# A change to a kernel

A Trainium2 kernel in raw Bass. Each change is traced through the code before it is run; then its result is given, and at the end why.

## The inputs

From the reference program:

~~~python
kernel_name = 'mk_cond_resid_d2_seqx_r4_56b5e0'
_drawn_inputs = setup_inputs
def setup_inputs(seed: int=0):
    np.random.seed(seed)
    _w = jnp.asarray
    def _rec_inputs():
        import jax
        import jax.numpy as jnp
        _rk = jax.random.key(seed)
        x = -0.000125 + 0.9999 * jax.random.normal(jax.random.fold_in(_rk, 1), (128, 64, 512), jnp.float32)
        _lenS = 64 - jax.random.randint(jax.random.fold_in(_rk, 7), (128,), 0, max(1, 64 // 4) + 1, jnp.int32)
        _lenS2 = 64 - jax.random.randint(jax.random.fold_in(_rk, 8), (128,), 0, max(1, 64 // 4) + 1, jnp.int32)
        cond_2048 = 0.000782532 + 0.100527 * jax.random.normal(jax.random.fold_in(_rk, 11), (128, 512), jnp.float32)
        return (x, cond_2048)
    x, cond_2048 = _rec_inputs()
    def _L0_cond_setup():
        import jax, jax.numpy as jnp
        import numpy as np
        key = jax.random.key(seed)
        k1, k2, k3 = jax.random.split(key, 3)
        B, L, D, K = (4, 1024, 512, 4)
        x = jax.random.normal(k1, (B, L, D), dtype=jnp.float32)
        w = jax.random.normal(k2, (K, 1, D), dtype=jnp.float32) * 0.1
        b = jax.random.normal(k3, (D,), dtype=jnp.float32) * 0.1
        return {'x': x, 'w': w, 'b': b}
    _L0_cond_all = _L0_cond_setup()
    _L0_cond_in = {k: v for k, v in _L0_cond_all.items() if k in ('b',)}
    del _L0_cond_all
    def _L1_cond_setup():
        import jax, jax.numpy as jnp
        import numpy as np
        B, T, D = (16, 128, 512)
        key = jax.random.key(seed)
        k0, k1, k2, k3 = jax.random.split(key, 4)
        scale = 1.0 / np.sqrt(D)
        return {'initial_state': jax.random.normal(k0, (B, D), jnp.float32), 'inputs': jax.random.normal(k1, (B, T, D), jnp.float32), 'W_ih': jax.random.normal(k2, (D, 3 * D), jnp.float32) * scale, 'W_hh': jax.random.normal(k3, (D, 3 * D), jnp.float32) * scale, 'b_ih': jnp.zeros((3 * D,), jnp.float32), 'b_hh': jnp.zeros((3 * D,), jnp.float32)}
    _L1_cond_all = _L1_cond_setup()
    _L1_cond_in = {k: v for k, v in _L1_cond_all.items() if k in ('W_ih', 'W_hh', 'b_ih', 'b_hh')}
    del _L1_cond_all
    return {'x': x, 'cond_2048': cond_2048, 'L0_cond_b': _L0_cond_in['b'], 'L1_cond_W_ih': _L1_cond_in['W_ih'], 'L1_cond_W_hh': _L1_cond_in['W_hh'], 'L1_cond_b_ih': _L1_cond_in['b_ih'], 'L1_cond_b_hh': _L1_cond_in['b_hh']}
def setup_inputs(seed=0):
    import zlib
    import numpy as np
    out = dict(_drawn_inputs(seed))
    spreads = {'L1_cond_b_ih': (0.0, 0.1), 'L1_cond_b_hh': (0.0, 0.272)}
    factors = {}
    for name, (base, spread) in spreads.items():
        noise = np.random.default_rng([zlib.crc32(name.encode()), seed]).standard_normal(out[name].shape)
        drawn = base * np.exp(spread * noise) if base else spread * noise
        out[name] = jnp.asarray(drawn.astype(out[name].dtype))
    for name, factor in factors.items():
        out[name] = (out[name] * factor).astype(out[name].dtype)
    return out
~~~

## The kernel

This version passes the check below. Parts that the changes do not touch are left out, as marked.

~~~python
from contextlib import ExitStack
import concourse.bass as bass
from concourse import mybir
P = 128
F32 = mybir.dt.float32
F32R = mybir.dt.float32r
ALU = mybir.AluOpType
ACT = mybir.ActivationFunctionType
KW = 4
BANK = 512
RING = 4
EARLY = 16
POINTS = 10
BULK_FIRST, BULK_LAST = 1, 13
def conv_residual_gru(
    nc: bass.Bass,
    x: bass.AP,
    taps: bass.AP,
    conv_b: bass.AP,
    w_ih: bass.AP,
    w_hh: bass.AP,
    b_ih: bass.AP,
    b_hh: bass.AP,
    out: bass.AP,
):
    B, T, D = x.shape
    K = taps.shape[0]
    NG = w_ih.shape[1]
    assert B == P and 2 * T == P and NG == 3 * D and D == 4 * P == BANK and K == 2 * T and taps.shape[1] == D
    KB = D // P
    R, Z, N = 0, D, 2 * D
    C0 = P // EARLY
    G0 = D // C0
    NB0 = G0 * P // BANK
    QUARTERS = 4
    PAIRS = D // 2
    NBANK = PAIRS // 2
    BLOCK = 4
    NBLOCK = PAIRS // BLOCK
    HL_RING, T_RING = 3, 4
    UNIT = 32
    NUNIT = PAIRS // UNIT
    STAGE = 16
    LATE = T - EARLY
    QUAD = 32
    QUADS = P // QUAD
    def in_order(tile):
        return tile[:, :].rearrange("b (k q r) -> b q k r", k=KB, r=QUAD)
    def gate_in_order(tile):
        return tile[:, :].rearrange("b (q k r) -> b q k r", k=KB, r=QUAD)
    def place_of(ch):
        return ch // QUAD % KB * P + ch // P * QUAD + ch % QUAD
    xres = nc.dram_tensor("xres", [T, D, B], F32, kind="Internal").ap()
    tap_pad = nc.dram_tensor("tap_pad", [2 * EARLY, D], F32, kind="Internal").ap()
    kernel_parts = nc.dram_tensor("kernel_parts", [D, 2, P], F32, kind="Internal").ap()
    top = [2048]
    def place(name, cols, dtype=F32, parts=P):
        t = nc.alloc_sbuf_tensor_at(name, [parts, cols], dtype, offset=top[0])
        top[0] += cols * KW
        return t
    hi, lo, raw, w_at = [], [], [], {}
    for name in ("ih", "hh"):
        w_at[name] = top[0]
# ... lines 64 to 66 left out
        top[0] = lo_at
        raw.append(place(f"w_{name}_raw", KB * NG))
    x_at = top[0]
    x_unit = [place(f"x_unit{n}", B * UNIT) for n in range(2)]
    toep_at = top[0]
    toep_span = place("toep_span", G0 * P, F32R)
    toep_end = top[0]
    TOEP = 2 * BLOCK * P
    toep = [toep_span[:, n * TOEP:(n + 1) * TOEP] for n in range(T_RING)]
    top[0] = toep_at + T_RING * TOEP * KW
    parts = [place(f"x_parts{n}", BLOCK * 2 * B, F32R) for n in range(HL_RING)]
    tmp = [place(f"tmp{n}", 2 * B) for n in range(2)]
    stage = [place(f"stage{n}", STAGE * B) for n in range(2)]
# ... lines 80 to 85 left out
    xT = [xT0, xT1, xT2, xT3]
# ... lines 87 to 90 left out
    bias_early = place("bias_early", G0)
    ident = place("ident", P)
    bias_d = place("bias_d", KB)
    assert top[0] <= nc.SBUF_PARTITION_SIZE_BYTES - 64
    top[0] = x_at
    x_early = place("x_early", B * G0)
    assert top[0] <= toep_at
    top[0] = toep_end
    toep_early = toep_span[:, :].bitcast(F32)
    quarter = [None] * QUARTERS
    for n in reversed(range(QUARTERS)):
        quarter[n] = place(f"early_result{n}", G0 // QUARTERS * B)
    assert top[0] <= gru_end
    top[0] = w_at["hh"]
    k_full = place("k_full", KB * P)
    k_parts = place("k_parts", KB * 2 * P, F32R)
    x_row, h0 = place("x_row", D), place("h0", D)
    x_row_by_k = place("x_row_by_k", D)
    tap_rows = place("tap_rows", D, parts=EARLY)
    tap_zeros = place("tap_zeros", D, parts=EARLY)
    lag0_row = place("lag0_row", 8, parts=EARLY)
    bias_tmp = place("bias_tmp", N)
    assert top[0] <= w_at["hh"] + KB * NG * KW
    ctx = ExitStack()
    with ctx:
        bank = [ctx.enter_context(nc.psum_tensor(f"bank{n}", [P, BANK], F32)) for n in range(8)]
        ps_r, ps_z, ps_in, ps_hn, ps_hT = bank[:5]
        conv_bank = bank[5:]
        ps_x0 = bank[7]
        def sem(name):
            return ctx.enter_context(nc.semaphore(name))
        ident_set = sem("ident_set")
        toep_zeroed = sem("toep_zeroed")
        toep_cleared = sem("toep_cleared")
        tap_rows_loaded = sem("tap_rows_loaded")
        lag0_row_set = sem("lag0_row_set")
        tap_zeros_set = sem("tap_zeros_set")
        tap_rows_ready = sem("tap_rows_ready")
        tap_pad_stored = sem("tap_pad_stored")
        h0_by_k_ready = sem("h0_by_k_ready")
        x_row_by_k_ready = sem("x_row_by_k_ready")
        k_zeroed = sem("k_zeroed")
        h0_loaded = sem("h0_loaded")
        x_row_loaded = sem("x_row_loaded")
        x_row_done = sem("x_row_done")
        x_early_loaded = sem("x_early_loaded")
        toep_early_loaded = sem("toep_early_loaded")
        bias_loaded = sem("bias_loaded")
        conv_bias_loaded = sem("conv_bias_loaded")
        bias_rz_ready = sem("bias_rz_ready")
# ... lines 141 to 147 left out
        w_hi_ready = sem("w_hi_ready")
# ... lines 149 to 153 left out
        early_stored = [sem(f"early_stored{n}") for n in range(QUARTERS)]
# ... lines 155 to 162 left out
        xT_loaded = [sem(f"xT_loaded{n}") for n in range(RING)]
# ... lines 164 to 184 left out
        ROUNDS = T // RING
        PEELED = EARLY // RING
        assert BULK_LAST < EARLY and (BULK_LAST - BULK_FIRST + 1) * POINTS >= NBANK
        def rounds(eng, body):
            for i in range(PEELED):
                for u in range(RING):
                    body(i, u)
            with eng.Fori(PEELED, ROUNDS - 1) as i:
                for u in range(RING):
                    body(i, u)
            for u in range(RING):
                body(ROUNDS - 1, u)
        def last(i, u):
            return not isinstance(i, bass.RuntimeValue) and i == ROUNDS - 1 and u == RING - 1
        def bulk_bank(t, point):
            if isinstance(t, int) and BULK_FIRST <= t <= BULK_LAST:
                m = (t - BULK_FIRST) * POINTS + point
                return m if m < NBANK else None
            return None
        def split_block(t, point):
            m = bulk_bank(t, point)
            if m is None or m % 2 or m // 2 + 2 >= NBLOCK:
                return None
            return m // 2 + 2
        GATES = ((R, Z, N), (R, N, Z))
        W_PARTS = [(w, k, g) for w in range(2) for g in GATES[w] for k in range(KB)]
        def w_cols(k, g):
            return slice(k * NG + g, k * NG + g + D)
        def on_pool(w, k, g):
            return k == KB - 1
        def number(w, k, g):
            before = W_PARTS[:W_PARTS.index((w, k, g)) + 1]
            return sum(on_pool(*part) == on_pool(w, k, g) for part in before)
        def low_weights(eng, w, k, g):
            cols = w_cols(k, g)
            return eng.tensor_tensor(lo[w][:, cols], raw[w][:, cols], hi[w][:, cols].bitcast(F32), ALU.subtract)
        def x_block(j):
            c0 = j % (UNIT // BLOCK) * BLOCK
            unit = j // (UNIT // BLOCK) % 2
            return x_unit[unit][:, :].rearrange("p (b g) -> p g b", g=UNIT)[:, c0:c0 + BLOCK, :]
        def part_block(j, low):
            return parts[j % HL_RING][:, :].rearrange("p (g l b) -> p g l b", l=2, b=B)[:, :, low, :]
        block = ctx.enter_context(nc.Block())
        @block.sync
        def _(sp):
            sp.dma_start(h0[:, :], taps).then_inc(h0_loaded, 16)
            sp.dma_start(tap_rows[:, :], taps[K - EARLY:K, :]).then_inc(tap_rows_loaded, 16)
            sp.dma_start(x_row[:, :], x[:, 0, :]).then_inc(x_row_loaded, 16)
            for c in range(C0):
                sp.dma_start(
                    x_early[c * EARLY:(c + 1) * EARLY, :].rearrange("s (b g) -> s b g", g=G0),
                    x[:, 0:EARLY, c * G0:(c + 1) * G0].rearrange("b s g -> s b g"),
                ).then_inc(x_early_loaded, 16)
            sp.wait_ge(toep_zeroed, 2)
            sp.wait_ge(tap_pad_stored, 16 * 2)
            for c in range(C0):
                first = tap_pad[:, c * G0:(c + 1) * G0]
                sp.dma_start(
                    toep_early[c * EARLY:(c + 1) * EARLY, c * EARLY * G0:(c + 1) * EARLY * G0].rearrange(
                        "s (u g) -> s u g", g=G0),
                    bass.AP(first.tensor, first.offset, [[D, EARLY], [D, EARLY], [1, G0]]),
                ).then_inc(toep_early_loaded, 16)
            def load_weights(w, matrix):
                for g in GATES[w]:
                    for q4 in range(QUADS):
                        sp.dma_start(
                            raw[w][q4 * QUAD:(q4 + 1) * QUAD, :].rearrange("r (k n) -> r k n", k=KB)[:, :, g:g + D],
                            matrix[q4 * P:(q4 + 1) * P, g:g + D].rearrange("(k r) n -> r k n", r=QUAD),
                        ).then_inc(raw_loaded[w][g // D], 16)
            load_weights(0, w_ih)
            for tile, source in ((bias_rz, b_ih[0:N]), (bias_tmp, b_hh[0:N]),
                                 (bias_in, b_ih[N:NG]), (bias_hn, b_hh[N:NG])):
                sp.dma_start(tile[:, :], source.partition_broadcast(P)).then_inc(bias_loaded, 16)
            load_weights(1, w_hh)
            for n in range(QUARTERS):
                sp.wait_ge(early_evicted, (n + 1) * NB0 // QUARTERS)
                per = G0 // QUARTERS
                for c in range(C0):
                    e = place_of(c * G0 + n * per)
                    sp.dma_start(xres[LATE:T, e:e + per, :].rearrange("u g b -> u (g b)"),
                                 quarter[n][c * EARLY:(c + 1) * EARLY, :]).then_inc(early_stored[n], 16)
            def load_xT(u, back):
                sp.dma_start(
                    xT[u][:, :].rearrange("p (k b) -> p k b", b=B),
                    xres[bass.ds(back, 1), :, :].rearrange("o (k p) b -> p (o k) b", p=P),
                ).then_inc(xT_loaded[u], 16)
            def load_x_quarter(unit, b4):
                for c in range(2):
                    ch = unit * 2 * UNIT + c * UNIT
                    bs = slice(b4 * B // 4, (b4 + 1) * B // 4)
                    sp.dma_start(
                        x_unit[unit % 2][c * T:(c + 1) * T, :].rearrange("s (b g) -> s b g", g=UNIT)[:, bs],
                        x[bs, :, ch:ch + UNIT].rearrange("b s g -> s b g"),
                    ).then_inc(x_unit_loaded[unit % 2], 16)
            def load_toep(j):
                unit, g = j * BLOCK // UNIT, j * BLOCK % UNIT
                for c in range(2):
                    ch = unit * 2 * UNIT + c * UNIT + g
                    first = kernel_parts[ch:ch + BLOCK, :, 0:T]
                    source = bass.AP(first.tensor, first.offset, [[1, T], [P, 2 * BLOCK], [1, T]])
                    sp.dma_start(
                        toep[j % T_RING][c * T:(c + 1) * T].bitcast(F32).rearrange(
                            "s (n e) -> s n e", e=P)[:, :, c * T:(c + 1) * T],
                        source,
                    ).then_inc(toep_loaded[j % T_RING], 16)
            def store_stage(n):
                unit, g = n * STAGE // UNIT, n * STAGE % UNIT
                sp.wait_ge(stage_ready, (n + 1) * STAGE // 2)
                for c in range(2):
                    e = place_of(unit * 2 * UNIT + c * UNIT + g)
                    sp.dma_start(xres[0:LATE, e:e + STAGE, :].rearrange("u g b -> u (g b)"),
                                 stage[n % 2][c * T:c * T + LATE, :]).then_inc(stage_stored[n % 2], 16)
            for n in range(QUARTERS):
                sp.wait_ge(early_stored[n], 16 * C0)
            load_xT(1, T - 2)
            sp.wait_ge(early_done, NB0)
            sp.wait_ge(toep_cleared, 1)
            sp.wait_ge(k_parts_stored, 16 * QUADS)
            for b4 in range(4):
                load_x_quarter(0, b4)
            for j in range(T_RING):
                load_toep(j)
            load_xT(2, T - 3)
            load_xT(3, T - 4)
            for b4 in range(4):
                load_x_quarter(1, b4)
            def bulk(t, point):
                m = bulk_bank(t, point)
                if m is None:
                    return
                if m % 2 == 0 and m >= 2 and m // 2 + 3 < NBLOCK:
                    sp.wait_ge(conv_done, m)
                    load_toep(m // 2 + 3)
                if m % 8 == 2 and m > 2:
                    store_stage(m // 8 - 1)
                unit, b4 = (m + 21) // 16, (m + 21) % 16 // 2
                if m % 2 and 2 <= unit < NUNIT and b4 < 4:
                    if b4 == 0:
                        sp.wait_ge(x_lo_ready, (unit - 1) * UNIT // BLOCK)
                    load_x_quarter(unit, b4)
            def store_out(u, t):
                for q4 in range(QUADS):
                    sp.dma_start(
                        out[:, bass.ds(t, 1), :].rearrange("(Q s) o (q e) -> q s Q (o e)", s=QUAD, e=P)[q4],
                        outZ[u % 2][q4 * QUAD:(q4 + 1) * QUAD, :].rearrange("s (Q e) -> s Q e", e=P),
                    ).then_inc(out_stored[u % 2], 16)
            def step(i, u):
                t = i * RING + u
                for point in range(POINTS):
                    bulk(t, point)
                sp.wait_ge(outZ_ready, t + 1)
                store_out(u, t)
                if isinstance(t, int):
                    if t + RING < EARLY:
                        load_xT(u, T - 1 - RING - t)
                    if t == BULK_LAST:
                        store_stage(NBANK * 2 // STAGE - 1)
                        for n in range(2):
                            sp.wait_ge(stage_stored[n], 32 * (PAIRS // STAGE // 2))
                        for late in range(EARLY, t + RING + 1):
                            load_xT(late % RING, T - 1 - late)
# ... lines 346 to 350 left out
            for n in range(2):
                sp.wait_ge(out_stored[n], 16 * QUADS * T // 2)
        @block.gpsimd
        def _(pool):
            nc.gpsimd.memset(ident[:, :], 0.0).then_inc(ident_set, 1)
            pool.wait_ge(ident_set, 1)
            nc.gpsimd.affine_select(out=ident[:, :], in_=ident[:, :], compare_op=ALU.not_equal, fill=1.0, base=0,
                                    pattern=[[-1, P]], channel_multiplier=1).then_inc(ident_set, 1)
            nc.gpsimd.memset(lag0_row[:, :], 0.0).then_inc(lag0_row_set, 1)
            pool.wait_ge(lag0_row_set, 1)
            nc.gpsimd.affine_select(out=lag0_row[:, :], in_=lag0_row[:, :], compare_op=ALU.not_equal, fill=1.0,
                                    base=1 - EARLY, pattern=[[0, 8]], channel_multiplier=1).then_inc(lag0_row_set, 1)
            nc.gpsimd.memset(tap_zeros[:, :], 0.0).then_inc(tap_zeros_set, 1)
            nc.gpsimd.memset(toep_early[:, 5 * G0 * P // 8:], 0.0).then_inc(toep_zeroed, 1)
            nc.gpsimd.memset(k_parts[:, :].bitcast(F32).rearrange("p (k j) -> p k j", j=P)[:, :, T:P],
                             0.0).then_inc(k_zeroed, 1)
            pool.wait_ge(bias_loaded, 16 * 4)
            nc.gpsimd.tensor_tensor(bias_rz[:, :], bias_rz[:, :], bias_tmp[:, :], ALU.add).then_inc(bias_rz_ready, 1)
            for n, (w, k, g) in enumerate(W_PARTS):
                if on_pool(w, k, g):
                    pool.wait_ge(w_hi_ready, n + 1)
                    low_weights(nc.gpsimd, w, k, g).then_inc(w_lo_pool_ready, 1)
            pool.wait_ge(early_done, NB0)
            nc.gpsimd.memset(toep_early[:, 0:T_RING * TOEP], 0.0).then_inc(toep_cleared, 1)
        @block.scalar
        def _(act):
            for q4 in range(QUADS):
                act.dma_start(bias_d[q4 * QUAD:(q4 + 1) * QUAD, :],
                              conv_b[q4 * P:(q4 + 1) * P].rearrange("(k r) -> r k", r=QUAD),
                              allow_slow_non_contiguous=True).then_inc(conv_bias_loaded, 16)
            for c in range(2):
                first = conv_b[c * UNIT:(c + 1) * UNIT]
                act.dma_start(bias_pair[c * T:(c + 1) * T, :].rearrange("s (n g) -> s n g", g=UNIT),
                              bass.AP(first.tensor, first.offset, [[0, T], [2 * UNIT, NUNIT], [1, UNIT]])
                              ).then_inc(conv_bias_loaded, 16)
            for c in range(C0):
                act.dma_start(bias_early[c * EARLY:(c + 1) * EARLY, :],
                              conv_b[c * G0:(c + 1) * G0].partition_broadcast(EARLY)).then_inc(conv_bias_loaded, 16)
            def tap_columns(tile):
                return tile[:, :].rearrange("p (k j) -> p k j", j=P)
            act.wait_ge(tap_zeros_set, 1)
            act.dma_start(tap_pad[EARLY:2 * EARLY, :], tap_zeros[:, :]).then_inc(tap_pad_stored, 16)
            act.wait_ge(tap_rows_ready, 1)
            act.dma_start(tap_pad[0:EARLY, :], tap_rows[:, :]).then_inc(tap_pad_stored, 16)
            act.wait_ge(x_row_loaded, 16)
            nc.scalar.activation(x_row_by_k[:, :].rearrange("b (k q r) -> b q k r", k=KB, r=QUAD),
                                 gate_in_order(x_row), ACT.Copy).then_inc(x_row_by_k_ready, 1)
            act.wait_ge(hT_done, 1)
            act.wait_ge(k_zeroed, 1)
            nc.scalar.activation(tap_columns(k_full)[:, :, 0:T], tap_columns(ps_hT)[:, :, T:P],
                                 ACT.Copy).then_inc(k_full_copied, 1)
            nc.scalar.activation(hT_hi[:, :], ps_hT[:, :], ACT.Copy).then_inc(hT_hi_ready, 1)
            act.wait_ge(k_full_ready, 1)
            nc.scalar.activation(k_parts[:, :].rearrange("p (k l j) -> p k l j", l=2, j=P)[:, :, 0, 0:T],
                                 tap_columns(k_full)[:, :, 0:T], ACT.Copy).then_inc(k_hi_ready, 1)
            act.wait_ge(conv_bias_loaded, 16 * (QUADS + 2 + C0))
            act.wait_ge(x_row_done, 1)
            for k in range(KB):
                nc.scalar.activation(xT[0][:, k * P:(k + 1) * P], ps_x0[:, k * P:(k + 1) * P], ACT.Identity,
                                     bias=bias_d[:, k:k + 1],
                                     scale=k_full[:, k * P + T - 1:k * P + T]).then_inc(y0_ready, 1)
            act.wait_ge(y0_ready, KB)
            nc.scalar.activation(xT_hi[:, :], xT[0][:, :], ACT.Copy).then_inc(xT_hi_ready, 1)
            act.wait_ge(k_lo_ready, 1)
            for q4 in range(QUADS):
# ... lines 416 to 418 left out
            def put_bias(psum, bias, done):
                nc.scalar.activation(psum[:, :], bias, ACT.Copy).then_inc(done, 1)
            def high_weights(which):
                for w, k, g in W_PARTS:
                    if w != which:
                        continue
                    if k == 0:
                        act.wait_ge(raw_loaded[w][g // D], 16 * QUADS)
                    cols = w_cols(k, g)
                    nc.scalar.activation(hi[w][:, cols], raw[w][:, cols], ACT.Copy).then_inc(w_hi_ready, 1)
            high_weights(0)
            act.wait_ge(bias_rz_ready, 1)
# ... lines 431 to 434 left out
            put_bias(ps_hn, bias_hn[:, :], bias_hn_put)
            act.wait_ge(y0_ready, KB)
            act.wait_ge(k_parts_stored, 16 * QUADS)
            high_weights(1)
            def split(j):
                if j is None:
                    return
                if j >= HL_RING:
                    act.wait_ge(conv_done, 2 * (j - HL_RING) + 2)
                unit = j // (UNIT // BLOCK)
                act.wait_ge(x_unit_loaded[unit % 2], 16 * 8 * (unit // 2 + 1))
                nc.scalar.activation(part_block(j, 0), x_block(j), ACT.Copy).then_inc(x_hi_ready, 1)
            def first_half(m):
                if m is None:
                    return
                act.wait_ge(conv_done, m + 1)
                if m >= 2:
                    act.wait_ge(stage_ready, m - 1)
                for pair in range(2):
                    nc.scalar.activation(tmp[m % 2][:, pair * B:(pair + 1) * B],
                                         conv_bank[m % 3][:, pair * 2 * B:pair * 2 * B + B], ACT.Identity,
                                         bias=bias_pair[:, 2 * m + pair:2 * m + pair + 1]).then_inc(tmp_ready, 1)
            def step(i, u):
                t = i * RING + u
                first_half(bulk_bank(t - 1, POINTS - 1))
                if not last(i, u):
                    act.wait_ge(xT_loaded[(u + 1) % RING], 16 * (i + 1))
                    act.wait_ge(gi_done, t + 1)
                    nc.scalar.activation(xT_hi[:, :], xT[(u + 1) % RING][:, :], ACT.Copy).then_inc(xT_hi_ready, 1)
                split(split_block(t, 0))
                first_half(bulk_bank(t, 0))
                if not isinstance(i, bass.RuntimeValue) and t == 0:
                    for n in range(QUARTERS):
                        act.wait_ge(early_stored[n], 16 * C0)
                act.wait_ge(gh_r_done, t + 1)
                nc.scalar.activation(r[:, :], ps_r[:, :], ACT.Sigmoid).then_inc(r_ready, 1)
                if not last(i, u):
# ... lines 472 to 494 left out
                if not last(i, u):
                    act.wait_ge(hT_done, t + 2)
                    nc.scalar.activation(hT_hi[:, :], ps_hT[:, :], ACT.Copy).then_inc(hT_hi_ready, 1)
                first_half(bulk_bank(t, 8))
                if not isinstance(i, bass.RuntimeValue) and t == BULK_FIRST - 1:
# ... lines 500 to 503 left out
        def _(dve):
            def low_part(lo_out, full, hi_in, hi_ready, lo_ready, count):
                dve.wait_ge(hi_ready, count)
                nc.vector.tensor_tensor(lo_out[:, :], full[:, :], hi_in[:, :].bitcast(F32),
                                        ALU.subtract).then_inc(lo_ready, 1)
            dve.wait_ge(h0_loaded, 16)
            nc.vector.tensor_copy(in_order(h), gate_in_order(h0)).then_inc(h0_by_k_ready, 1)
            dve.wait_ge(tap_rows_loaded, 16)
            dve.wait_ge(lag0_row_set, 2)
            nc.vector.tensor_scalar(tap_rows[:, :], tap_rows[:, :], lag0_row[:, 0:1], None,
                                    ALU.add).then_inc(tap_rows_ready, 1)
            nc.vector.memset(toep_early[:, 0:5 * G0 * P // 8], 0.0).then_inc(toep_zeroed, 1)
            dve.wait_ge(k_full_copied, 1)
            lag0 = k_full[:, :].rearrange("p (k j) -> p k j", j=P)[:, :, T - 1:T]
            nc.vector.tensor_scalar(lag0, lag0, 1.0, None, ALU.add).then_inc(k_full_ready, 1)
            low_part(hT_lo, ps_hT, hT_hi, hT_hi_ready, hT_lo_ready, 1)
            dve.wait_ge(k_hi_ready, 1)
            k_pair = k_parts[:, :].rearrange("p (k l j) -> p k l j", l=2, j=P)
            nc.vector.tensor_tensor(k_pair[:, :, 1, 0:T], k_full[:, :].rearrange("p (k j) -> p k j", j=P)[:, :, 0:T],
                                    k_pair[:, :, 0, 0:T].bitcast(F32), ALU.subtract).then_inc(k_lo_ready, 1)
            low_part(xT_lo, xT[0], xT_hi, xT_hi_ready, xT_lo_ready, 1)
            def early_evict(n):
                dve.wait_ge(early_done, n + 1)
                if n == 0:
                    dve.wait_ge(conv_bias_loaded, 16 * (QUADS + 2 + C0))
                per = BANK // B
                g = n * per
                at = n % (NB0 // QUARTERS) * BANK
                nc.vector.tensor_tensor(
                    quarter[n * QUARTERS // NB0][:, at:at + BANK].rearrange("p (g b) -> p g b", b=B),
                    conv_bank[n % 3][:, :].rearrange("p (g b) -> p g b", b=B),
                    bias_early[:, g:g + per].unsqueeze(2).to_broadcast([P, per, B]),
                    ALU.add).then_inc(early_evicted, 1)
            for n, (w, k, g) in enumerate(W_PARTS):
                if n < NB0:
                    early_evict(n)
                if not on_pool(w, k, g):
                    dve.wait_ge(w_hi_ready, n + 1)
                    low_weights(nc.vector, w, k, g).then_inc(w_lo_ready, 1)
            def split(j):
                if j is None:
                    return
                dve.wait_ge(x_hi_ready, j + 1)
                nc.vector.tensor_tensor(part_block(j, 1), x_block(j), part_block(j, 0).bitcast(F32),
                                        ALU.subtract).then_inc(x_lo_ready, 1)
            def second_half(m):
                if m is None:
                    return
                dve.wait_ge(tmp_ready, 2 * (m + 1))
                s = m // (STAGE // 2)
                if m % (STAGE // 2) == 0 and s >= 2:
                    dve.wait_ge(stage_stored[s % 2], 32 * (s // 2))
                at = m % (STAGE // 2) * 2 * B
                nc.vector.tensor_tensor(
# ... lines 558 to 561 left out
            def step(i, u):
# ... lines 563 to 582 left out
                nc.vector.tensor_tensor(q[:, :], z[:, :], q[:, :], ALU.mult).then_inc(z_part_ready, 1)
                dve.wait_ge(z_part_ready, t + 1)
                nc.vector.tensor_tensor(in_order(h), gate_in_order(n_gate), gate_in_order(q), ALU.add).then_inc(h_ready, 1)
                split(split_block(t, 4))
                second_half(bulk_bank(t, 4))
# ... lines 588 to 594 left out
                else:
                    dve.wait_ge(hT_done, t + 2)
                second_half(bulk_bank(t, 8))
                if isinstance(i, bass.RuntimeValue) or t > 0:
                    dve.wait_ge(outZ_ready, t)
                nc.vector.tensor_tensor(outT[:, :].rearrange("p (Q k s) -> p k Q s", k=KB, s=QUAD),
                                        xT[u][:, :].rearrange("p (k Q s) -> p k Q s", k=KB, s=QUAD),
                                        ps_hT[:, :].rearrange("p (k Q s) -> p k Q s", k=KB, s=QUAD),
                                        ALU.add).then_inc(outT_ready, 1)
                dve.wait_ge(outT_ready, t + 1)
                if isinstance(i, bass.RuntimeValue) or t >= 2:
                    dve.wait_ge(out_stored[u % 2], 16 * QUADS * (2 * i + u // 2))
                nc.vector.transpose(outZ[u % 2][:, :], outT[:, :]).then_inc(outZ_ready, 1)
                if not isinstance(i, bass.RuntimeValue) and t == BULK_FIRST - 1:
                    split(0)
# ... lines 610 to 612 left out
        def _(pe):
            def transpose(psum, done, source):
                for k in range(KB):
                    mm = nc.tensor.transpose(psum[:, k * P:(k + 1) * P], source[:, k * P:(k + 1) * P], ident[:, :])
                mm.then_inc(done, 1)
            pe.wait_ge(ident_set, 2)
            pe.wait_ge(h0_by_k_ready, 1)
            transpose(ps_hT, hT_done, h)
            pe.wait_ge(x_row_by_k_ready, 1)
            transpose(ps_x0, x_row_done, x_row_by_k)
            pe.wait_ge(hT_hi_ready, 1)
            for psum in (ps_r, ps_z, ps_in, ps_hn):
                mm = nc.tensor.matmul(psum[:, :], hT_hi[:, 0:P], hT_hi[:, :], start=True, stop=True)
            mm.then_inc(banks_opened, 1)
            pe.wait_ge(toep_early_loaded, 16 * C0)
            pe.wait_ge(x_early_loaded, 16 * C0)
            pe.wait_ge(y0_ready, KB)
            for g in range(G0):
                n, slot = g * B // BANK, g * B % BANK
                if slot == 0 and n >= 3:
                    pe.wait_ge(early_evicted, n - 2)
                mm = nc.tensor.matmul(conv_bank[n % 3][:, slot:slot + B],
                                      toep_early.rearrange("p (m g) -> p g m", g=G0)[:, g, :],
                                      x_early[:, :].rearrange("p (b g) -> p g b", g=G0)[:, g, :],
                                      start=True, stop=True)
                if slot + B == BANK:
                    mm.then_inc(early_done, 1)
            def block_product(psum, part_hi, part_lo, w, gate, k, stop):
                rows = slice(k * P, (k + 1) * P)
                cols = w_cols(k, gate)
                for n, (a, b) in enumerate(((part_hi, hi), (part_hi, lo), (part_lo, hi))):
                    mm = nc.tensor.matmul(psum[:, :], a[:, rows], b[w][:, cols], start=False, stop=stop and n == 2,
                                          skip_group_check=True)
                return mm
            def low_weights_ready(w, k, g):
                pe.wait_ge(w_lo_pool_ready if on_pool(w, k, g) else w_lo_ready, number(w, k, g))
            def bulk(m):
                if m is None:
                    return
                if m >= 3:
                    pe.wait_ge(stage_ready, m - 2)
                elif m == 0:
                    pe.wait_ge(early_evicted, NB0)
                if m % 2 == 0:
                    j = m // 2
                    pe.wait_ge(toep_loaded[j % T_RING], 32 * (j // T_RING + 1))
                    pe.wait_ge(x_lo_ready, j + 1)
                for pair in range(2):
                    j, slot = (2 * m + pair) // BLOCK, (2 * m + pair) % BLOCK
                    for low in range(2):
                        at = (slot * 2 + low) * P
                        mm = nc.tensor.matmul(conv_bank[m % 3][:, pair * 2 * B:(pair + 1) * 2 * B],
                                              toep[j % T_RING][:, at:at + P],
                                              parts[j % HL_RING][:, slot * 2 * B:(slot + 1) * 2 * B],
                                              start=low == 0, stop=low == 1)
                mm.then_inc(conv_done, 1)
            pe.wait_ge(xT_lo_ready, 1)
            for psum, gate, put in ((ps_r, R, bias_r_put), (ps_z, Z, bias_z_put), (ps_in, N, bias_in_put)):
                pe.wait_ge(put, 1)
                for k in range(KB):
                    low_weights_ready(0, k, gate)
                    mm = block_product(psum, xT_hi, xT_lo, 0, gate, k, gate == N and k == KB - 1)
            mm.then_inc(gi_done, 1)
            GROUPS = 6 * KB
# ... lines 677 to 679 left out
                def product(psum, part_hi, part_lo, w, gate, stop, done=None):
                    for k in range(KB):
                        if isinstance(t, int) and t == 0 and w == 1:
                            low_weights_ready(1, k, gate)
                        mm = block_product(psum, part_hi, part_lo, w, gate, k, stop and k == KB - 1)
                        if done is not None and k == KB - 1:
                            mm.then_inc(done, 1)
                        g = group[0]
                        group[0] += 1
                        if g * POINTS // GROUPS != (g + 1) * POINTS // GROUPS:
                            bulk(bulk_bank(t, g * POINTS // GROUPS))
# ... lines 691 to 709 left out
_INS = ["x", "cond_2048", "L0_cond_b", "L1_cond_W_ih", "L1_cond_W_hh", "L1_cond_b_ih", "L1_cond_b_hh"]
_OUTS = [((128, 64, 512), "float32")]
def kernel(**inputs):
# ... lines 713 to 718 left out
    for name in _INS:
        a = _np.ascontiguousarray(inputs[name])
        arrays[f"in_{name}_dram"] = a
        args.append(nc.dram_tensor(f"in_{name}_dram", a.shape, _mybir.dt.from_np(a.dtype), kind="ExternalInput").ap())
    for i, (shape, dtype) in enumerate(_OUTS):
        dt = _mybir.dt.from_np(_np.dtype(dtype))
        args.append(nc.dram_tensor(f"out_{i}_dram", shape, dt, kind="ExternalOutput").ap())
# ... lines 726 to 729 left out
~~~

## The check

Each version is built for the chip and then run in the instruction-level simulator with its race detector on. The run must end, and the outputs must be finite and agree with the reference within bounds. A version can fail by a data race, a semaphore race, a deadlock, NaN or inf, wrong values, a read of memory that it has not written, or a refusal by the build. The simulator fills memory that was never written with NaN and refuses most reads of bytes that still belong to an earlier tile.

## Change 1, to the kernel above

~~~diff
--- before.py
+++ after.py
@@ -50,7 +50,8 @@
         return tile[:, :].rearrange("b (q k r) -> b q k r", k=KB, r=QUAD)
     def place_of(ch):
         return ch // QUAD % KB * P + ch // P * QUAD + ch % QUAD
-    xres = nc.dram_tensor("xres", [T, D, B], F32, kind="Internal").ap()
+    early = nc.dram_tensor("early", [P, G0, B], F32, kind="Internal").ap()
+    xres = nc.dram_tensor("xres", [LATE, D, B], F32, kind="Internal").ap()
     tap_pad = nc.dram_tensor("tap_pad", [2 * EARLY, D], F32, kind="Internal").ap()
     kernel_parts = nc.dram_tensor("kernel_parts", [D, 2, P], F32, kind="Internal").ap()
     top = [2048]
@@ -69,11 +70,9 @@
     x_at = top[0]
     x_unit = [place(f"x_unit{n}", B * UNIT) for n in range(2)]
     toep_at = top[0]
-    toep_span = place("toep_span", G0 * P, F32R)
-    toep_end = top[0]
     TOEP = 2 * BLOCK * P
-    toep = [toep_span[:, n * TOEP:(n + 1) * TOEP] for n in range(T_RING)]
-    top[0] = toep_at + T_RING * TOEP * KW
+    toep_ring = place("toep_ring", T_RING * TOEP, F32R)
+    toep = [toep_ring[:, n * TOEP:(n + 1) * TOEP] for n in range(T_RING)]
     parts = [place(f"x_parts{n}", BLOCK * 2 * B, F32R) for n in range(HL_RING)]
     tmp = [place(f"tmp{n}", 2 * B) for n in range(2)]
     stage = [place(f"stage{n}", STAGE * B) for n in range(2)]
@@ -95,8 +94,8 @@
     top[0] = x_at
     x_early = place("x_early", B * G0)
     assert top[0] <= toep_at
-    top[0] = toep_end
-    toep_early = toep_span[:, :].bitcast(F32)
+    top[0] = toep_at
+    toep_early = place("toep_early", G0 * P)
     quarter = [None] * QUARTERS
     for n in reversed(range(QUARTERS)):
         quarter[n] = place(f"early_result{n}", G0 // QUARTERS * B)
@@ -104,13 +103,18 @@
     top[0] = w_at["hh"]
     k_full = place("k_full", KB * P)
     k_parts = place("k_parts", KB * 2 * P, F32R)
-    x_row, h0 = place("x_row", D), place("h0", D)
     x_row_by_k = place("x_row_by_k", D)
     tap_rows = place("tap_rows", D, parts=EARLY)
     tap_zeros = place("tap_zeros", D, parts=EARLY)
+    tap_blocks = place("tap_blocks", EARLY * G0)
+    in_block = place("in_block", C0)
+    block_rows = place("block_rows", P, parts=C0)
+    conv_b_rows = place("conv_b_rows", G0, parts=C0)
     lag0_row = place("lag0_row", 8, parts=EARLY)
     bias_tmp = place("bias_tmp", N)
     assert top[0] <= w_at["hh"] + KB * NG * KW
+    top[0] = w_at["hh"] + KB * NG * KW
+    x_row, h0 = place("x_row", D), place("h0", D)
     ctx = ExitStack()
     with ctx:
         bank = [ctx.enter_context(nc.psum_tensor(f"bank{n}", [P, BANK], F32)) for n in range(8)]
@@ -120,7 +124,14 @@
         def sem(name):
             return ctx.enter_context(nc.semaphore(name))
         ident_set = sem("ident_set")
-        toep_zeroed = sem("toep_zeroed")
+        toep_early_ready = sem("toep_early_ready")
+        toep_early_dve_ready = sem("toep_early_dve_ready")
+        tap_blocks_loaded = sem("tap_blocks_loaded")
+        in_block_set = sem("in_block_set")
+        block_rows_set = sem("block_rows_set")
+        conv_b_rows_loaded = sem("conv_b_rows_loaded")
+        bias_early_done = sem("bias_early_done")
+        bias_early_ready = sem("bias_early_ready")
         toep_cleared = sem("toep_cleared")
         tap_rows_loaded = sem("tap_rows_loaded")
         lag0_row_set = sem("lag0_row_set")
@@ -134,7 +145,6 @@
         x_row_loaded = sem("x_row_loaded")
         x_row_done = sem("x_row_done")
         x_early_loaded = sem("x_early_loaded")
-        toep_early_loaded = sem("toep_early_loaded")
         bias_loaded = sem("bias_loaded")
         conv_bias_loaded = sem("conv_bias_loaded")
         bias_rz_ready = sem("bias_rz_ready")
@@ -218,6 +228,8 @@
         def low_weights(eng, w, k, g):
             cols = w_cols(k, g)
             return eng.tensor_tensor(lo[w][:, cols], raw[w][:, cols], hi[w][:, cols].bitcast(F32), ALU.subtract)
+        def toep_early_block(c):
+            return toep_early[:, :].rearrange("p (g q u h) -> p q h u g", g=G0, q=QUADS, u=EARLY)[:, c // 2, c % 2]
         def x_block(j):
             c0 = j % (UNIT // BLOCK) * BLOCK
             unit = j // (UNIT // BLOCK) % 2
@@ -227,23 +239,15 @@
         block = ctx.enter_context(nc.Block())
         @block.sync
         def _(sp):
+            sp.dma_start(tap_rows[:, :], taps[K - EARLY:K, :]).then_inc(tap_rows_loaded, 16)
             sp.dma_start(h0[:, :], taps).then_inc(h0_loaded, 16)
-            sp.dma_start(tap_rows[:, :], taps[K - EARLY:K, :]).then_inc(tap_rows_loaded, 16)
             sp.dma_start(x_row[:, :], x[:, 0, :]).then_inc(x_row_loaded, 16)
-            for c in range(C0):
+            for b4 in range(4):
+                bs = slice(b4 * B // 4, (b4 + 1) * B // 4)
                 sp.dma_start(
-                    x_early[c * EARLY:(c + 1) * EARLY, :].rearrange("s (b g) -> s b g", g=G0),
-                    x[:, 0:EARLY, c * G0:(c + 1) * G0].rearrange("b s g -> s b g"),
+                    x_early[:, :].rearrange("p (b g) -> p b g", g=G0)[:, bs],
+                    x[bs, 0:EARLY, :].rearrange("b s (c g) -> (s c) b g", g=G0),
                 ).then_inc(x_early_loaded, 16)
-            sp.wait_ge(toep_zeroed, 2)
-            sp.wait_ge(tap_pad_stored, 16 * 2)
-            for c in range(C0):
-                first = tap_pad[:, c * G0:(c + 1) * G0]
-                sp.dma_start(
-                    toep_early[c * EARLY:(c + 1) * EARLY, c * EARLY * G0:(c + 1) * EARLY * G0].rearrange(
-                        "s (u g) -> s u g", g=G0),
-                    bass.AP(first.tensor, first.offset, [[D, EARLY], [D, EARLY], [1, G0]]),
-                ).then_inc(toep_early_loaded, 16)
             def load_weights(w, matrix):
                 for g in GATES[w]:
                     for q4 in range(QUADS):
@@ -255,19 +259,27 @@
             for tile, source in ((bias_rz, b_ih[0:N]), (bias_tmp, b_hh[0:N]),
                                  (bias_in, b_ih[N:NG]), (bias_hn, b_hh[N:NG])):
                 sp.dma_start(tile[:, :], source.partition_broadcast(P)).then_inc(bias_loaded, 16)
+            sp.wait_ge(h0_by_k_ready, 1)
+            sp.wait_ge(x_row_by_k_ready, 1)
             load_weights(1, w_hh)
             for n in range(QUARTERS):
                 sp.wait_ge(early_evicted, (n + 1) * NB0 // QUARTERS)
                 per = G0 // QUARTERS
-                for c in range(C0):
-                    e = place_of(c * G0 + n * per)
-                    sp.dma_start(xres[LATE:T, e:e + per, :].rearrange("u g b -> u (g b)"),
-                                 quarter[n][c * EARLY:(c + 1) * EARLY, :]).then_inc(early_stored[n], 16)
+                sp.dma_start(early[:, n * per:(n + 1) * per, :].rearrange("m g b -> m (g b)"),
+                             quarter[n][:, :]).then_inc(early_stored[n], 16)
+            def load_early_xT(t):
+                for q4 in range(QUADS):
+                    sp.dma_start(
+                        xT[t % RING][q4 * QUAD:(q4 + 1) * QUAD, :].rearrange("r (k b) -> r k b", b=B),
+                        early.rearrange("(q u h) (l r) b -> q u r (h l) b", q=QUADS, u=EARLY, r=QUAD)[
+                            q4, EARLY - 1 - t],
+                    ).then_inc(xT_loaded[t % RING], 16)
             def load_xT(u, back):
-                sp.dma_start(
-                    xT[u][:, :].rearrange("p (k b) -> p k b", b=B),
-                    xres[bass.ds(back, 1), :, :].rearrange("o (k p) b -> p (o k) b", p=P),
-                ).then_inc(xT_loaded[u], 16)
+                for half in range(QUADS):
+                    sp.dma_start(
+                        xT[u][half * QUAD:(half + 1) * QUAD, :].rearrange("p (k b) -> p k b", b=B),
+                        xres[bass.ds(back, 1), :, :].rearrange("o (k q p) b -> q p (o k) b", p=QUAD, q=QUADS)[half],
+                    ).then_inc(xT_loaded[u], 16)
             def load_x_quarter(unit, b4):
                 for c in range(2):
                     ch = unit * 2 * UNIT + c * UNIT
@@ -295,8 +307,8 @@
                     sp.dma_start(xres[0:LATE, e:e + STAGE, :].rearrange("u g b -> u (g b)"),
                                  stage[n % 2][c * T:c * T + LATE, :]).then_inc(stage_stored[n % 2], 16)
             for n in range(QUARTERS):
-                sp.wait_ge(early_stored[n], 16 * C0)
-            load_xT(1, T - 2)
+                sp.wait_ge(early_stored[n], 16)
+            load_early_xT(1)
             sp.wait_ge(early_done, NB0)
             sp.wait_ge(toep_cleared, 1)
             sp.wait_ge(k_parts_stored, 16 * QUADS)
@@ -304,8 +316,8 @@
                 load_x_quarter(0, b4)
             for j in range(T_RING):
                 load_toep(j)
-            load_xT(2, T - 3)
-            load_xT(3, T - 4)
+            load_early_xT(2)
+            load_early_xT(3)
             for b4 in range(4):
                 load_x_quarter(1, b4)
             def bulk(t, point):
@@ -336,7 +348,7 @@
                 store_out(u, t)
                 if isinstance(t, int):
                     if t + RING < EARLY:
-                        load_xT(u, T - 1 - RING - t)
+                        load_early_xT(t + RING)
                     if t == BULK_LAST:
                         store_stage(NBANK * 2 // STAGE - 1)
                         for n in range(2):
@@ -361,7 +373,10 @@
             nc.gpsimd.affine_select(out=lag0_row[:, :], in_=lag0_row[:, :], compare_op=ALU.not_equal, fill=1.0,
                                     base=1 - EARLY, pattern=[[0, 8]], channel_multiplier=1).then_inc(lag0_row_set, 1)
             nc.gpsimd.memset(tap_zeros[:, :], 0.0).then_inc(tap_zeros_set, 1)
-            nc.gpsimd.memset(toep_early[:, 5 * G0 * P // 8:], 0.0).then_inc(toep_zeroed, 1)
+            nc.gpsimd.tensor_copy(
+                block_rows[:, :].rearrange("c (q u h) -> c q u h", q=QUADS, u=EARLY),
+                ident[0:C0, 0:C0].rearrange("c (q h) -> c q h", q=QUADS).unsqueeze(2).to_broadcast(
+                    [C0, QUADS, EARLY, 2])).then_inc(block_rows_set, 1)
             nc.gpsimd.memset(k_parts[:, :].bitcast(F32).rearrange("p (k j) -> p k j", j=P)[:, :, T:P],
                              0.0).then_inc(k_zeroed, 1)
             pool.wait_ge(bias_loaded, 16 * 4)
@@ -371,9 +386,20 @@
                     pool.wait_ge(w_hi_ready, n + 1)
                     low_weights(nc.gpsimd, w, k, g).then_inc(w_lo_pool_ready, 1)
             pool.wait_ge(early_done, NB0)
-            nc.gpsimd.memset(toep_early[:, 0:T_RING * TOEP], 0.0).then_inc(toep_cleared, 1)
+            nc.gpsimd.memset(toep_ring[:, :].bitcast(F32), 0.0).then_inc(toep_cleared, 1)
         @block.scalar
         def _(act):
+            def tap_columns(tile):
+                return tile[:, :].rearrange("p (k j) -> p k j", j=P)
+            act.wait_ge(tap_zeros_set, 1)
+            act.dma_start(tap_pad[EARLY:2 * EARLY, :], tap_zeros[:, :]).then_inc(tap_pad_stored, 16)
+            act.wait_ge(tap_rows_ready, 1)
+            act.dma_start(tap_pad[0:EARLY, :], tap_rows[:, :]).then_inc(tap_pad_stored, 16)
+            act.dma_start(conv_b_rows[:, :], conv_b.rearrange("(c g) -> c g", g=G0)).then_inc(conv_b_rows_loaded, 16)
+            act.wait_ge(tap_pad_stored, 16 * 2)
+            act.dma_start(tap_blocks[:, :].rearrange("p (u g) -> p u g", g=G0),
+                          bass.AP(tap_pad.tensor, tap_pad.offset, [[G0, P], [D, EARLY], [1, G0]])
+                          ).then_inc(tap_blocks_loaded, 16)
             for q4 in range(QUADS):
                 act.dma_start(bias_d[q4 * QUAD:(q4 + 1) * QUAD, :],
                               conv_b[q4 * P:(q4 + 1) * P].rearrange("(k r) -> r k", r=QUAD),
@@ -383,15 +409,6 @@
                 act.dma_start(bias_pair[c * T:(c + 1) * T, :].rearrange("s (n g) -> s n g", g=UNIT),
                               bass.AP(first.tensor, first.offset, [[0, T], [2 * UNIT, NUNIT], [1, UNIT]])
                               ).then_inc(conv_bias_loaded, 16)
-            for c in range(C0):
-                act.dma_start(bias_early[c * EARLY:(c + 1) * EARLY, :],
-                              conv_b[c * G0:(c + 1) * G0].partition_broadcast(EARLY)).then_inc(conv_bias_loaded, 16)
-            def tap_columns(tile):
-                return tile[:, :].rearrange("p (k j) -> p k j", j=P)
-            act.wait_ge(tap_zeros_set, 1)
-            act.dma_start(tap_pad[EARLY:2 * EARLY, :], tap_zeros[:, :]).then_inc(tap_pad_stored, 16)
-            act.wait_ge(tap_rows_ready, 1)
-            act.dma_start(tap_pad[0:EARLY, :], tap_rows[:, :]).then_inc(tap_pad_stored, 16)
             act.wait_ge(x_row_loaded, 16)
             nc.scalar.activation(x_row_by_k[:, :].rearrange("b (k q r) -> b q k r", k=KB, r=QUAD),
                                  gate_in_order(x_row), ACT.Copy).then_inc(x_row_by_k_ready, 1)
@@ -403,7 +420,14 @@
             act.wait_ge(k_full_ready, 1)
             nc.scalar.activation(k_parts[:, :].rearrange("p (k l j) -> p k l j", l=2, j=P)[:, :, 0, 0:T],
                                  tap_columns(k_full)[:, :, 0:T], ACT.Copy).then_inc(k_hi_ready, 1)
-            act.wait_ge(conv_bias_loaded, 16 * (QUADS + 2 + C0))
+            act.wait_ge(bias_early_done, 1)
+            nc.scalar.activation(bias_early[:, :], conv_bank[1][:, 0:G0], ACT.Copy).then_inc(bias_early_ready, 1)
+            act.wait_ge(tap_blocks_loaded, 16)
+            act.wait_ge(in_block_set, 1)
+            for c in range(C0 // 2):
+                nc.scalar.activation(toep_early_block(c), tap_blocks[:, :].rearrange("p (u g) -> p u g", g=G0),
+                                     ACT.Identity, scale=in_block[:, c:c + 1]).then_inc(toep_early_ready, 1)
+            act.wait_ge(conv_bias_loaded, 16 * (QUADS + 2))
             act.wait_ge(x_row_done, 1)
             for k in range(KB):
                 nc.scalar.activation(xT[0][:, k * P:(k + 1) * P], ps_x0[:, k * P:(k + 1) * P], ACT.Identity,
@@ -458,14 +482,14 @@
                 t = i * RING + u
                 first_half(bulk_bank(t - 1, POINTS - 1))
                 if not last(i, u):
-                    act.wait_ge(xT_loaded[(u + 1) % RING], 16 * (i + 1))
+                    act.wait_ge(xT_loaded[(u + 1) % RING], 16 * QUADS * (i + 1))
                     act.wait_ge(gi_done, t + 1)
                     nc.scalar.activation(xT_hi[:, :], xT[(u + 1) % RING][:, :], ACT.Copy).then_inc(xT_hi_ready, 1)
                 split(split_block(t, 0))
                 first_half(bulk_bank(t, 0))
                 if not isinstance(i, bass.RuntimeValue) and t == 0:
                     for n in range(QUARTERS):
-                        act.wait_ge(early_stored[n], 16 * C0)
+                        act.wait_ge(early_stored[n], 16)
                 act.wait_ge(gh_r_done, t + 1)
                 nc.scalar.activation(r[:, :], ps_r[:, :], ACT.Sigmoid).then_inc(r_ready, 1)
                 if not last(i, u):
@@ -512,7 +536,9 @@
             dve.wait_ge(lag0_row_set, 2)
             nc.vector.tensor_scalar(tap_rows[:, :], tap_rows[:, :], lag0_row[:, 0:1], None,
                                     ALU.add).then_inc(tap_rows_ready, 1)
-            nc.vector.memset(toep_early[:, 0:5 * G0 * P // 8], 0.0).then_inc(toep_zeroed, 1)
+            dve.wait_ge(ident_set, 2)
+            nc.vector.reduce_sum(in_block[:, :], ident[:, :].rearrange("p (s c) -> p c s", c=C0),
+                                 mybir.AxisListType.X).then_inc(in_block_set, 1)
             dve.wait_ge(k_full_copied, 1)
             lag0 = k_full[:, :].rearrange("p (k j) -> p k j", j=P)[:, :, T - 1:T]
             nc.vector.tensor_scalar(lag0, lag0, 1.0, None, ALU.add).then_inc(k_full_ready, 1)
@@ -521,11 +547,16 @@
             k_pair = k_parts[:, :].rearrange("p (k l j) -> p k l j", l=2, j=P)
             nc.vector.tensor_tensor(k_pair[:, :, 1, 0:T], k_full[:, :].rearrange("p (k j) -> p k j", j=P)[:, :, 0:T],
                                     k_pair[:, :, 0, 0:T].bitcast(F32), ALU.subtract).then_inc(k_lo_ready, 1)
+            dve.wait_ge(tap_blocks_loaded, 16)
+            dve.wait_ge(in_block_set, 1)
+            for c in range(C0 // 2, C0):
+                nc.vector.tensor_scalar(toep_early_block(c), tap_blocks[:, :].rearrange("p (u g) -> p u g", g=G0),
+                                        in_block[:, c:c + 1], None, ALU.mult).then_inc(toep_early_dve_ready, 1)
             low_part(xT_lo, xT[0], xT_hi, xT_hi_ready, xT_lo_ready, 1)
             def early_evict(n):
                 dve.wait_ge(early_done, n + 1)
                 if n == 0:
-                    dve.wait_ge(conv_bias_loaded, 16 * (QUADS + 2 + C0))
+                    dve.wait_ge(bias_early_ready, 1)
                 per = BANK // B
                 g = n * per
                 at = n % (NB0 // QUARTERS) * BANK
@@ -624,15 +655,20 @@
             for psum in (ps_r, ps_z, ps_in, ps_hn):
                 mm = nc.tensor.matmul(psum[:, :], hT_hi[:, 0:P], hT_hi[:, :], start=True, stop=True)
             mm.then_inc(banks_opened, 1)
-            pe.wait_ge(toep_early_loaded, 16 * C0)
-            pe.wait_ge(x_early_loaded, 16 * C0)
+            pe.wait_ge(conv_b_rows_loaded, 16)
+            pe.wait_ge(block_rows_set, 1)
+            nc.tensor.matmul(conv_bank[1][:, 0:G0], block_rows[:, :], conv_b_rows[:, :], start=True,
+                             stop=True).then_inc(bias_early_done, 1)
+            pe.wait_ge(toep_early_ready, C0 // 2)
+            pe.wait_ge(toep_early_dve_ready, C0 // 2)
+            pe.wait_ge(x_early_loaded, 16 * 4)
             pe.wait_ge(y0_ready, KB)
             for g in range(G0):
                 n, slot = g * B // BANK, g * B % BANK
                 if slot == 0 and n >= 3:
                     pe.wait_ge(early_evicted, n - 2)
                 mm = nc.tensor.matmul(conv_bank[n % 3][:, slot:slot + B],
-                                      toep_early.rearrange("p (m g) -> p g m", g=G0)[:, g, :],
+                                      toep_early[:, g * P:(g + 1) * P],
                                       x_early[:, :].rearrange("p (b g) -> p g b", g=G0)[:, g, :],
                                       start=True, stop=True)
                 if slot + B == BANK:
~~~

### Trace

1. Inventory of the diff, in order.
- DRAM: new `early` [128, 64, 128]; `xres` shrinks to [LATE=48, 512, 128].
- SBUF: `toep_ring` (4096 columns) and an aliased `toep_early` (8192 columns) replace `toep_span`. New `tap_blocks`, `in_block`, `block_rows`, `conv_b_rows` sit in the `w_at["hh"]` area. `x_row` and `h0` move 24576 bytes above it.
- Semaphores: `toep_zeroed` and `toep_early_loaded` go; eight arrive.
- SP: `x_early` comes in four DMAs with rows (s c); two waits precede `load_weights(1)`; each quarter is stored by one DMA; `load_early_xT` is new and `load_xT` is split in four.
- Pool: a copy into `block_rows`; the clear now names `toep_ring`.
- ACT: tap DMAs come first, then the `tap_blocks` load, a bias copy and four block products; wait counts change.
- DVE: `in_block` reduction, four block products, a new wait in `early_evict`.
- PE: a bias matmul into `conv_bank[1]`, new waits, contiguous stationary slices.

2. Layout of the early convolution. Row p = s*8+c holds x at step s, channels c*64+g. The `tap_blocks` pattern `[[G0, P], [D, EARLY], [1, G0]]` gives p*64+u*512+g, which is tap_pad[s+u, c*64+g]. Its largest offset is 8128+7680+63 = 15871, inside 16384. `in_block[p, c]` sums ident over columns equal to c mod 8, giving 1 where p%8 == c. `toep_early_block(c)` selects q=c//2, h=c%2, so output row m = q*32+u*2+h. These agree with the old banded product in a new order.

3. Does the bias use the same order? `block_rows[c, (q u h)]` copies ident[c, q*2+h], so output row m selects conv_b row c. The columns are g. It agrees.

4. Is `early` read back into the right places? `"(q u h) (l r) b -> q u r (h l) b"` gives channel q*128+h*64+l*32+r. `place_of` gives (2h+l)*128+q*32+r: partition q*32+r, k=2h+l, as loaded. The strides 8192 for h and 4096 for l merge. Index EARLY-1-t at t=1 is 14, which matches the old row T-2 = 48+14. `load_xT` is now used for t >= 16, so rows reach at most 47 and fit.

5. Counts. Each xT load adds 4*16 = 64, and ACT waits `16 * QUADS * (i + 1)`: 64 at i=0, 128 at i=1, 1024 at i=15. `early_stored[n]` gets 16 and both waiters ask 16. `conv_bias_loaded` gets 4+2 DMAs, and the wait is 96. `x_early_loaded` reaches 64. All are met.

6. Could the new startup waits form a cycle? DVE makes `tap_rows_ready` after Pool's `lag0_row_set` 2. ACT then stores the taps, loads the blocks, copies `x_row`, and waits for PE's `hT_done`. PE's bias matmul needs `hT_hi_ready`, already raised by ACT, and `block_rows_set`. ACT's `bias_early_done` follows. DVE needs `k_hi_ready`, which ACT issues earlier. The chain ends. The early matmul into `conv_bank[1]` cannot overtake ACT's bias read, because PE waits for `toep_early_ready` 4, raised later on ACT.

7. Space in the hh high area: 2048+4096+2048+2048+2048+4096+32+512+256+32+4096 = 21312 bytes, below 24576. `h0` and `x_row` go above it, where the raw hh weights apparently begin (the placement lines are partly omitted, but `top[0] = lo_at` precedes `raw`). `load_weights(1)` waits for `h0_by_k_ready` and `x_row_by_k_ready`, so their readers are finished.

8. Who reads the remaining startup tiles before ACT writes `hi[1]` over them? `tap_blocks` starts at byte 2048+4096+3*2048 = 12288, so it covers columns 3072 to 4095 of `hi[1]`. The part k=2, g=R is `slice(3072, 3584)`, and k=2, g=Z is 3584 to 4095. `high_weights(1)` therefore overwrites all of `tap_blocks`. `in_block`, columns 4096 to 4103, is overwritten by k=2, g=N (4096 to 4607).

9. Readers of `tap_blocks`: ACT for c 0..3, covered before the write by ACT's own wait for `y0_ready` KB, raised by later ACT instructions, and DVE for c 4..7, with `in_block[:, c:c + 1]` as scalar. The DVE reads increment only `toep_early_dve_ready`, whose only printed waiter is PE: `pe.wait_ge(toep_early_dve_ready, C0 // 2)`. Does anything bring that back to ACT before `high_weights(1)`?

10. ACT's later waits, one by one (`conv_bias_loaded` is raised by ACT's own DMAs).
- `k_lo_ready` is raised by the DVE instruction before the four products; it says nothing of them.
- `y0_ready` is ACT's own, and `x_row_done` is a PE transpose far earlier.
- `k_parts_stored` comes from DMAs issued after `k_lo_ready`.
- `bias_rz_ready` comes from Pool after `bias_loaded`, with no DVE product behind it.
- `raw_loaded[1]` comes from SP, which waited only for `h0_by_k_ready` (DVE's first copy) and `x_row_by_k_ready`.
- `raw_loaded[0]` has no such wait at all.

Lines 416 to 418 and 431 to 434 are omitted. The gap before `put_bias(ps_hn, ...)` deals with the other biases, and `banks_opened` is raised on PE before PE waits for the products. No printed line carries the DVE reads to ACT.

11. Were the other temporaries guarded? `k_full` read by DVE is closed by `k_lo_ready`, the tap rows by ACT's own `tap_pad_stored` wait, `block_rows` and `conv_b_rows` by `bias_early_done`, and `bias_tmp` by `bias_rz_ready`. Only DVE's `tap_blocks` and `in_block` reads lack such a line. The Trainium skill's architecture overview says engines run in parallel and are ordered only through semaphores, so this write after read between ACT and DVE is unordered, however late the write usually is.

12. A second place: Pool's copy reads `ident[0:C0, 0:C0]` with no `ident_set` 2 wait. Partitions 0 to 7 belong to one Q7 core, for which the GPSIMD page describes in-order shares, and a later memset's `lag0_row_set` is waited for in between. This one is weaker. DVE, by contrast, does wait for `ident_set` 2, and waits for its own `in_block_set`.

13. Weighing: layouts, counts and liveness hold, so values should be right if timing is kind. The unordered pair is DVE's read of `tap_blocks` and `in_block` against ACT's `hi[1]` write at k=2. A detector that follows semaphore ordering should report it; only an unseen wait would save the version. The forecast is a data race.

Verdict before the run: it fails with a data race (chance of passing: 22 in 100).

### Result

The version failed with a data race.

~~~text
RaceCondition: Single-core race (core 0)
WRITE(w_hh_hi_52) without proper synchronization with prior op READ(tap_blocks_99) which is DVE instruction #10, but this WRITE is only synchronized with DVE instructions through #6.
Prior Instruction I-2101 : DVE TensorScalarPtr out=[dt.float32@toep_early_89_set+97:[[8192, 128], [2, 16], [128, 64]]] in=[dt.float32@tap_blocks_99_set:[[1024, 128], [1, 1024]], dt.float32@in_block_100_set+7:[[8, 128], [1, 1]]] op0=AluOpType.mult reverse0=False op1=AluOpType.bypass reverse1=False apply_transpose=False is_tensor_scalar_addr=False is_scalar_tensor_tensor=False is_tensor_tensor_scan=False negate_second_output=False  update:S[toep_early_dve_ready]++1
Current Instruction I-946 : ACT Activation out=[dt.float32r@w_hh_hi_52_set+3072:[[6144, 128], [1, 512]]] in=[dt.float32@w_hh_raw_54_set+3072:[[6144, 128], [1, 512]], 0, 1, 0] func=ActivationFunctionType.Copy  update:S[w_hi_ready]++1
~~~

## Trying a fix

Steps 8 to 10 found this. DVE #10 is product c=7 (`in_block_100_set+7`, output +97); #6 is the `k_lo_ready` subtraction. ACT's write at `w_hh_hi_52_set+3072` is k=2, R. ACT must await all four products before `high_weights(1)`, covering `in_block` too.

~~~diff
--- before.py
+++ after.py
@@ -460,4 +460,5 @@
             act.wait_ge(y0_ready, KB)
             act.wait_ge(k_parts_stored, 16 * QUADS)
+            act.wait_ge(toep_early_dve_ready, C0 // 2)
             high_weights(1)
             def split(j):
~~~

The count 4 is reached only after products c=4 to c=7, so every DVE read of `tap_blocks` and `in_block` precedes ACT's overwrite. DVE needs only `tap_blocks_loaded`, `in_block_set` and earlier ACT work to raise it, so no cycle arises. The count is never exceeded. Other printed readers of the temporaries already have waits. What remains is a second fault hidden behind this race, perhaps resting on left-out lines; a pass is likely. Chance of passing: 85 in 100.

The patched version passed the check.

The pass confirms that the wait of 4 orders the reported pair; the patched version was not run on a chip. It cures the fault, slightly early: the k=0 and k=1 parts of R touch neither tile and need no such wait. The forecast's "DVE needs only" is false: DVE also passes `h0_loaded`, `tap_rows_loaded`, `lag0_row_set` and `ident_set`. None of these follows `high_weights(1)`, so no cycle arises.

## Why change 1 failed

The rule is the message's: a write must be synchronized with the earlier read of those bytes, and a semaphore that only PE awaits orders ACT only where something raised after PE's wait reaches a wait of ACT. The message shows that nothing did so before this write. In the kernel before change 1 neither tile existed; DVE's last reads of startup tiles in that area, of `k_full` and `k_parts`, were covered by `k_lo_ready`. A chip gives no more order than this, so a DVE product could read weights in place of taps there; whether ACT's write would arrive early enough was not tested.

The trace in hindsight. The forecast of a data race was right. Steps 8 to 10 decided it and hold. Step 10 rested partly on left-out lines (416 to 418 and 431 to 434), which the race message settles: no wait in them reached the four products. Step 7's placement of the raw weights also rests on left-out lines. The doubt in step 12, Pool's read of `ident` without a wait on `ident_set` 2, stands unchanged in the patched version, and the check does not object: the later `lag0_row_set` wait lies in between.

To carry over. When a change adds startup tiles to a region that a later tile overwrites, list every engine and DMA that reads or writes them, the overwriting engine included, and find, for each, a wait or an explicit drain, or a chain of waits through other engines, that puts the overwrite after its last access.
